# A change to a kernel

A Trainium2 kernel in raw Bass for eight cores. Each change is traced through the code before it is run; then its result is given, and at the end why.

## The inputs

From the reference program:

~~~python
kernel_name = 'mk_seq_postln_d1_jaxref_1024_0c76b8'
def setup_inputs(seed: int = 0):
    np.random.seed(seed)
    _w = jnp.asarray
    def _L0_attn_setup():
        import jax, jax.numpy as jnp
        import numpy as np
        B, S, D = (4, 2048, 1024)
        DK, DV = (1024, 1024)
        key = jax.random.key(seed)
        ks = jax.random.split(key, 5)
        x = jax.random.normal(ks[0], (B, S, D), dtype=jnp.float32)
        scale = 1.0 / np.sqrt(D)
        Wq = jax.random.normal(ks[1], (D, DK), dtype=jnp.float32) * scale
        Wk = jax.random.normal(ks[2], (D, DK), dtype=jnp.float32) * scale
        Wv = jax.random.normal(ks[3], (D, DV), dtype=jnp.float32) * scale
        Wo = jax.random.normal(ks[4], (DV, DV), dtype=jnp.float32) * (1.0 / np.sqrt(DV))
        return {'x': x, 'Wq': Wq, 'Wk': Wk, 'Wv': Wv, 'Wo': Wo}
    _L0_attn_in = _L0_attn_setup()
    def _L0_ffn_setup():
        import jax, jax.numpy as jnp
        import numpy as np
        EMBED_DIM = 1024
        HIDDEN_DIM = 4096
        NUM_EXPERTS = 8
        TOP_K = 2
        key = jax.random.key(seed)
        ks = jax.random.split(key, 4)
        std1 = float(np.sqrt(2.0 / EMBED_DIM))
        std2 = float(np.sqrt(2.0 / HIDDEN_DIM))
        x = jax.random.normal(ks[0], (1, 2048, EMBED_DIM), dtype=jnp.float32)
        w_router = jax.random.normal(ks[1], (EMBED_DIM, NUM_EXPERTS), dtype=jnp.float32) * 0.02
        w1 = jax.random.normal(ks[2], (NUM_EXPERTS, EMBED_DIM, HIDDEN_DIM), dtype=jnp.float32) * std1
        b1 = jnp.zeros((NUM_EXPERTS, HIDDEN_DIM), dtype=jnp.float32)
        w2 = jax.random.normal(ks[3], (NUM_EXPERTS, HIDDEN_DIM, EMBED_DIM), dtype=jnp.float32) * std2
        b2 = jnp.zeros((NUM_EXPERTS, EMBED_DIM), dtype=jnp.float32)
        return {'x': x, 'w_router': w_router, 'w1': w1, 'b1': b1, 'w2': w2, 'b2': b2}
    _L0_ffn_in = _L0_ffn_setup()
    _d = {
        "L0_attn_x": _L0_attn_in["x"],
        "L0_attn_Wq": _L0_attn_in["Wq"],
        "L0_attn_Wk": _L0_attn_in["Wk"],
        "L0_attn_Wv": _L0_attn_in["Wv"],
        "L0_attn_Wo": _L0_attn_in["Wo"],
        "L0_ffn_w_router": _L0_ffn_in["w_router"],
        "L0_ffn_w1": _L0_ffn_in["w1"],
        "L0_ffn_b1": _L0_ffn_in["b1"],
        "L0_ffn_w2": _L0_ffn_in["w2"],
        "L0_ffn_b2": _L0_ffn_in["b2"],
    }
    _x0 = _d["L0_attn_x"]
    _d["L0_attn_x"] = jax.random.normal(jax.random.fold_in(jax.random.key(seed), 1), (8, 4096, 1024), dtype=_x0.dtype)
    del _x0
    return _d
~~~

## The kernel

This version passes the check below. Parts that the changes do not touch are left out, as marked.

~~~python
import numpy as np
import ml_dtypes
import concourse.bass as bass
import concourse.mybir as mybir
from concourse.bass_utils import run_bass_kernel_spmd
F32 = mybir.dt.float32
BF16 = mybir.dt.bfloat16
U32 = mybir.dt.uint32
AF = mybir.ActivationFunctionType
ALU = mybir.AluOpType
AX = mybir.AxisListType
S = 4096
DM = 1024
DH = 4096
NE = 8
DC = DM // 128
HC = DH // 128
NT = S // 128
NG = NT // 2
NEG = -1.0e30
EPS = 1e-5
STAGES = [(12, 4), (8, 2), (7, 1)]
NS = sum(n for n, _ in STAGES)
NBIG = STAGES[0][0]
CONV_FLIGHT = 4
def blocks_of(qt):
    return qt // 4 + 1
def blocks_before(qt):
    return sum(blocks_of(t) for t in range(qt))
def strips_of(g):
    return g // 2 + 1
def strips_before(g):
    return sum(strips_of(i) for i in range(g))
def build_nc():
    nc = bass.Bass("TRN2", target_bir_lowering=False)
    T, V, A, G, SP = nc.tensor, nc.vector, nc.scalar, nc.gpsimd, nc.sync
    def dram_in(name, shape):
        return nc.dram_tensor(name, shape, F32, kind="ExternalInput").ap()
    def dram(name, shape, dt):
        return nc.dram_tensor(name, shape, dt, kind="Internal").ap()
    x_h = dram_in("x", [S, DM])
    wq_h = dram_in("wq", [DM, DM])
    wk_h = dram_in("wk", [DM, DM])
    wv_h = dram_in("wv", [DM, DM])
# ... lines 45 to 48 left out
    w2_h = dram_in("w2", [NE, DH, DM])
    b2_h = dram_in("b2", [NE, DM])
    y_h = nc.dram_tensor("y", [S, DM], F32, kind="ExternalOutput").ap()
    w1t = [dram(f"w1t{i}", [NE * 128, DC * 1024], BF16) for i in range(4)]
    w2t = [dram(f"w2t{i}", [NE * 128, 4 * DM], BF16) for i in range(8)]
    g_h = dram("gq", [NG, 128, DC, 256], BF16)
    x1_h = dram("x1_dram", [S, DM], BF16)
    list_h = dram("places", [NE * S, 2], U32)
    og_h = dram("og", [2 * S, DM], BF16)
    f32 = np.float32
    ar = np.arange
# ... lines 60 to 65 left out
    sacc_c = nc.inline_tensor(np.tile(32.0 * ar(8), (128, 1)).astype(ml_dtypes.bfloat16), "saccc")
# ... lines 67 to 71 left out
    rows = lambda v: np.tile(np.asarray(v, f32).reshape(1, -1), (128, 1))
    parts = [
# ... lines 74 to 82 left out
        ("p4", (128.0 * ar(4)[None, :] + ar(128)[:, None]).astype(f32)),
        ("p", ar(128)[:, None].astype(f32)),
        ("eps", np.full((128, 1), EPS, f32)),
        ("pw1", (ar(4)[:, None] + 512.0 * ar(8)[None, :]).reshape(1, 32) + 4.0 * ar(128)[:, None]),
    ]
    at, col = {}, 0
    for n, a in parts:
        at[n] = slice(col, col + a.shape[1])
        col += a.shape[1]
    cst_c = nc.inline_tensor(np.concatenate([a.astype(f32) for _, a in parts], 1), "cstc")
    def sem(name):
        return nc.alloc_semaphore(name)
    def sbt(name, shape, dt):
        return nc.alloc_sbuf_tensor(name, shape, dt)
# ... lines 97 to 99 left out
    before = sbt("before", [128, 128], BF16)
    ones = sbt("ones", [128, 128], BF16)
    cst = sbt("cst", [128, col], F32)
# ... lines 103 to 125 left out
    def attention_memory():
        with nc.sbuf_tensor("x_tm", [128, NT, DM], BF16) as x_tm, \
                nc.sbuf_tensor("xT", [128, 8, DC, 512], BF16) as xT, \
                nc.sbuf_tensor("wvo", [128, DC, DM], BF16) as wvo:
            def prep():
                with nc.sbuf_tensor("wa", [128, DC, DM], BF16) as wa, \
                        nc.sbuf_tensor("wk_raw", [128, DC, DM], BF16) as wk_raw, \
                        nc.sbuf_tensor("wqT", [128, DC, DM], BF16) as wqT:
                    return wa, wk_raw, wqT
            def loop():
                with nc.sbuf_tensor("row", [128, 3, S], BF16) as row, \
                        nc.sbuf_tensor("pT", [128, 2, 4, 256], BF16) as pT, \
                        nc.sbuf_tensor("gq_sb", [128, 2, DC, 256], BF16) as gq, \
                        nc.sbuf_tensor("uT", [128, DC, 256], BF16) as uT, \
                        nc.sbuf_tensor("xr32", [128, 2, DM], F32) as xr32, \
                        nc.sbuf_tensor("x1t", [128, 2, DM], BF16) as x1t, \
                        nc.sbuf_tensor("x1T", [128, 2, DC, 128], BF16) as x1T:
                    return row, pT, gq, uT, xr32, x1t, x1T
            return x_tm, xT, wvo, prep(), loop()
    x_tm, xT, wvo, prep_mem, loop_mem = attention_memory()
    wa, wk_raw, wqT = prep_mem
    row, pT, gq, uT, xr32, x1t, x1T = loop_mem
    def flat(ap):
        return ap.rearrange("p a b c -> p (a b c)")
    wv_raw = flat(xT[:, 2:4]).rearrange("p (a b) -> p a b", b=DM)
# ... lines 151 to 153 left out
    b2cut = wvo[0:8, 2:5, :]
    wkT = x_tm[:, 16:24, :]
    b1raw = x_tm[0:8, 24:32, :].rearrange("p a b -> p (a b)").bitcast(F32)
    gst = wk_raw[:].rearrange("p a b -> p (a b)").rearrange("p (s c t) -> p s c t", s=2, c=DC)
    def expert_memory():
        with nc.sbuf_tensor("hT", [128, HC, 512], BF16) as hT, \
                nc.sbuf_tensor("w1_sb", [128, 4, DC, 1024], BF16) as w1, \
                nc.sbuf_tensor("w2_sb", [128, 8, 4, DM], BF16) as w2, \
                nc.sbuf_tensor("idx", [128, NS, 4], U32) as idx, \
                nc.sbuf_tensor("lst", [128, NS, 4, 2], U32) as lst, \
                nc.sbuf_tensor("widx", [128, NS], U32) as widx, \
                nc.sbuf_tensor("w1idx", [128, NBIG, 4, DC], U32) as w1idx, \
                nc.sbuf_tensor("ohj", [128, NS, NE], F32) as ohj, \
                nc.sbuf_tensor("b1x", [128, HC, NE], F32) as b1x, \
                nc.sbuf_tensor("b1j", [128, 2, HC], F32) as b1j, \
                nc.sbuf_tensor("xr_sb", [128, 4, DM], BF16) as xr, \
                nc.sbuf_tensor("xgT", [128, DC, 512], BF16) as xgT, \
                nc.sbuf_tensor("orow", [128, 4, DM], BF16) as orow, \
                nc.sbuf_tensor("wT", [24, S], BF16) as wT:
            return hT, w1, w2, idx, lst, widx, w1idx, ohj, b1x, b1j, xr, xgT, orow, wT
    (hT, w1, w2, idx, lst, widx, w1idx, ohj, b1x, b1j, xr, xgT, orow, wT) = expert_memory()
    scratch = hT[:].rearrange("p a b -> p (a b)").bitcast(F32)
    scol = 0
    def cut(*shape):
        nonlocal scol
        n = int(np.prod(shape))
        ap = scratch[:, scol:scol + n]
        scol += n
        if len(shape) == 2:
            ap = ap.rearrange("p (a b) -> p a b", b=shape[1])
        return ap
# ... lines 185 to 202 left out
    mt_e = cut(NS + 1)
# ... lines 204 to 206 left out
    mt_same = cut(NS)
    mt_w = cut(NS)
    mt_w1 = cut(NBIG, 32)
    mt_w24 = cut(NT * 12).bitcast(BF16).rearrange("p (t e) -> p t e", e=24)
    NCB = 4
    cbuf = w1[:].rearrange("p a b c -> p (a b c)")
    c_x1 = cbuf[:, 0:NCB * DM].rearrange("p (a b) -> p a b", b=DM)
# ... lines 214 to 216 left out
    bS = nc.alloc_psum_tensor("bS", [128, 2, 512], F32)
    bT = nc.alloc_psum_tensor("bT", [128, 512], F32)
    bR = nc.alloc_psum_tensor("bR", [128, 512], F32)
    bU = nc.alloc_psum_tensor("bU", [128, 4, 512], F32)
# ... lines 221 to 227 left out
    s_w = {n: sem(f"{n}_in") for n in ("wq", "wk", "wv", "wo")}
# ... lines 229 to 232 left out
    s_mm = sem("pe_prep_product")
    s_mmA = sem("act_prep_product_out")
    s_mmV = sem("dve_prep_product_out")
    s_gst = [sem(f"g_out{i}") for i in range(2)]
    s_gq = [sem(f"g_in{i}") for i in range(2)]
    s_b1 = sem("pe_b1_transposed")
    s_b1v = sem("dve_b1_out")
    s_b2v = sem("dve_b2_cut")
    s_bo = sem("biases_out")
    s_S = sem("pe_scores")
# ... lines 243 to 267 left out
    s_conv2 = [sem(f"w2_converted{i}") for i in range(CONV_FLIGHT)]
# ... lines 269 to 281 left out
    s_w2 = [sem(f"w2_in{i}") for i in range(8)]
# ... lines 283 to 298 left out
    TR = ([("wq", c) for c in range(8)] + [("wk", c) for c in range(8)] +
          [("wv", c) for c in range(8)] + [("x", t) for t in range(NT)])
    MM = ([("a", c, h) for c in range(8) for h in range(2)] +
# ... lines 302 to 305 left out
    def copied(count, even):
        return (count + 1) // 2 if even else count // 2
    def tr_source(k):
        kind, c = k
        if kind == "x":
            return lambda d: x_tm[:, c, d * 128:(d + 1) * 128]
        src = {"wq": wa, "wk": wk_raw, "wv": wv_raw}[kind]
        return lambda d: src[:, c, d * 128:(d + 1) * 128]
    def tr_target(k):
        kind, c = k
        if kind == "x":
            return xT[:, c // 4, :, (c % 4) * 128:(c % 4 + 1) * 128]
        dst = {"wq": wqT, "wk": wkT, "wv": wvT}[kind]
        return dst[:, :, c * 128:(c + 1) * 128]
    def mm_target(k):
        kind, c, h = k
        if kind == "g":
            return gst[:, c % 2, h, :]
        return {"a": wa, "vo": wvo}[kind][:, c, h * 512:(h + 1) * 512]
    tiles = [m for n, m in STAGES for _ in range(n)]
    tiles_before = [sum(tiles[:i]) for i in range(NS + 1)]
    def pe_program():
        def transposes(k):
            i = tr_at[k]
            if i >= 4:
                T.wait_ge(s_trA if i % 2 == 0 else s_trV, copied(i - 3, i % 2 == 0))
            src = tr_source(k)
            for d in range(8):
                ins = T.transpose(bU16[:, i % 4, d * 128:(d + 1) * 128], src(d), eye[:])
            ins.then_inc(s_tr, 1)
        def product(k, left, right):
            i = mm_at[k]
            if i >= 2:
                T.wait_ge(s_mmA if i % 2 == 0 else s_mmV, copied(i - 1, i % 2 == 0))
            for d in range(DC):
                ins = T.matmul(bS[:, i % 2, :], left(d), right(d), start=(d == 0),
                               stop=(d == DC - 1))
            ins.then_inc(s_mm, 1)
        def all_copied(count):
            T.wait_ge(s_trA, copied(count, True))
            T.wait_ge(s_trV, copied(count, False))
        def all_products_out(count):
            T.wait_ge(s_mmA, copied(count, True))
            T.wait_ge(s_mmV, copied(count, False))
# ... lines 350 to 430 left out
        def x1_transposes(qt):
            T.wait_ge(s_x1, qt + 1)
            if qt % 2 == 0:
                T.wait_ge(s_pos, qt // 2)
            else:
                T.wait_ge(s_R1a, qt)
            for d in range(DC):
                ins = T.transpose(bR16[:, d * 128:(d + 1) * 128],
                                  x1t[:, qt % 2, d * 128:(d + 1) * 128], eye[:])
            ins.then_inc(s_R1, 1)
        def logits(g):
            T.wait_ge(s_R1a, 2 * g + 2)
            for t in range(2):
                for d in range(DC):
                    ins = T.matmul(bR[:, t * 8:(t + 1) * 8], x1T[:, t, d, :], wr_sb[:, d, :],
                                   start=(d == 0), stop=(d == DC - 1))
            ins.then_inc(s_R2, 1)
        def ranks(g):
            T.wait_ge(s_sel, g + 1)
            for t in range(2):
                o = bR[:, 16 + t * 8:24 + t * 8]
                T.matmul(o, before[:], sel[:, t, :], start=True, stop=False)
                if t:
                    T.matmul(o, ones[:], sel[:, 0, :], start=False, stop=False)
                ins = T.matmul(o, ones[:], sacc[:], start=False, stop=True)
            ins.then_inc(s_R3, 1)
        def attention_out(g):
            T.wait_ge(s_Ua, g + 1)
            T.wait_ge(s_Uv, g + 1)
            for t in range(2):
                for h in range(2):
                    for d in range(DC):
                        ins = T.matmul(bU[:, 2 * t + h, :], uT[:, d, t * 128:(t + 1) * 128],
                                       wvo[:, d, h * 512:(h + 1) * 512], start=(d == 0),
                                       stop=(d == DC - 1))
                ins.then_inc(s_O, 1)
# ... lines 467 to 502 left out
        def rows_transposes(k, i):
            m = tiles_before[k] + i
            if i == 0:
                T.wait_ge(s_xr, 16 * tiles_before[k + 1])
            if m >= 1:
                T.wait_ge(s_Xv, m)
            for d in range(DC):
                ins = T.transpose(bX16[:, d * 128:(d + 1) * 128],
                                  xr[:, i, d * 128:(d + 1) * 128], eye[:])
            ins.then_inc(s_X, 1)
# ... lines 513 to 526 left out
        def expert_out(k, i):
# ... lines 528 to 530 left out
            for c in range(HC):
                if i == 0:
                    T.wait_ge(s_gelu, HC * k + c + 1)
                    if c % 4 == 0:
                        T.wait_ge(s_w2[c // 4], 16 * (k + 1))
                for h in range(2):
                    ins = T.matmul(bU[:, 2 * (m % 2) + h, :], hT[:, c, i * 128:(i + 1) * 128],
                                   w2[:, c // 4, c % 4, h * 512:(h + 1) * 512],
# ... lines 539 to 546 left out
        for k in range(NS):
            hidden(k)
            for i in range(tiles[k]):
                if k + 1 < NS and i < tiles[k + 1]:
                    rows_transposes(k + 1, i)
                expert_out(k, i)
        T.wait_ge(s_Fv, tiles_before[NS])
        for t in range(NT):
            T.wait_ge(s_cx[t % NCB], 32 * (t // NCB + 1))
# ... lines 556 to 566 left out
    def w1_count(k):
        return 16 * (DC * min(k + 1, NBIG) + max(0, k + 1 - NBIG))
    def dve_program():
        vv = 0
        def own(ins):
            nonlocal vv
            ins.then_inc(s_own, 1)
            vv += 1
            V.wait_ge(s_own, vv)
        V.wait_ge(s_const, 16 * 9)
        V.wait_ge(s_b1, 1)
        V.tensor_copy(out=b1T[:].rearrange("p a b -> p (a b)"), in_=bT[:, 0:HC * NE]).then_inc(s_b1v, 1)
        own(V.tensor_copy(out=b2cut[:, 0, :], in_=b2raw))
        own(V.tensor_sub(b2raw, b2raw, b2cut[:, 0, :]))
        own(V.tensor_copy(out=b2cut[:, 1, :], in_=b2raw))
        own(V.tensor_sub(b2raw, b2raw, b2cut[:, 1, :]))
        V.tensor_copy(out=b2cut[:, 2, :], in_=b2raw).then_inc(s_b2v, 1)
        def copy_transposes(k):
            i = tr_at[k]
            if i % 2 == 1:
                V.wait_ge(s_tr, i + 1)
                V.tensor_copy(out=tr_target(k),
                              in_=bU16[:, i % 4, :].rearrange("p (a b) -> p a b", b=128)
                              ).then_inc(s_trV, 1)
        def product_out(k):
            i = mm_at[k]
            if i % 2 == 1:
                V.wait_ge(s_mm, i + 1)
                if i == 17:
                    V.wait_ge(s_bo, 16 * 3)
                if k[0] != "g":
                    V.tensor_copy(out=mm_target(k), in_=bS[:, i % 2, :]).then_inc(s_mmV, 1)
                else:
                    if k[1] >= 2 and k[2] == 1:
                        V.wait_ge(s_gst[k[1] % 2], 32 * (k[1] // 2))
                    V.tensor_scalar_mul(mm_target(k), bS[:, i % 2, :], 1.0 / 32.0
                                        ).then_inc(s_mmV, 1)
        for k in TR[:16]:
# ... lines 605 to 616 left out
        def scores_out(qt):
            nb = blocks_of(qt)
            r = row[:, qt % 3, :]
            m = mx[:, qt % 2, :]
            if qt >= 2:
                V.wait_ge(s_max, qt - 1)
            for b in range(nb):
                i = blocks_before(qt) + b
                w = min(512, (qt + 1) * 128 - b * 512)
                V.wait_ge(s_S, i + 1)
                V.tensor_scalar(out=r[:, b * 512:b * 512 + w], in0=bS[:, i % 2, 0:w],
                                scalar1=0.0, scalar2=None, op0=ALU.add, op1=ALU.max,
                                accum_out=m[:, b:b + 1]).then_inc(s_Sv, 1)
            V.wait_ge(s_Sv, blocks_before(qt + 1))
            V.tensor_reduce(out=nm[:, qt % 4:qt % 4 + 1], in_=m[:, 0:nb], axis=AX.X, op=ALU.max,
                            negate=True).then_inc(s_max, 1)
        def sum_out(g):
            V.wait_ge(s_PV, strips_before(g + 1))
            V.tensor_copy(out=uT[:, 4:8, :].rearrange("p a b -> p (a b)"),
                          in_=bU[:, 2:4, :].rearrange("p a b -> p (a b)")).then_inc(s_Uv, 1)
# ... lines 637 to 652 left out
        def positions(g):
            V.wait_ge(s_R3, g + 1)
            rk = bR[:, 16:32].rearrange("p (a b) -> p a b", b=8)
            V.tensor_tensor(out=tmp[:, :, 0, :], in0=oh[:, :, 0, :], in1=rk, op=ALU.mult)
            own(V.tensor_tensor(out=tmp[:, :, 1, :], in0=oh[:, :, 1, :], in1=rk, op=ALU.mult))
            own(V.tensor_reduce(out=posf[:], in_=tmp[:], axis=AX.X, op=ALU.add))
            own(V.tensor_copy(out=pos[:, 2 * g:2 * g + 2, :], in_=posf[:]))
            own(V.tensor_add(sacc[:], sacc[:], sel[:, 0, :]))
            V.tensor_add(sacc[:], sacc[:], sel[:, 1, :]).then_inc(s_pos, 1)
        def weights(g):
            V.wait_ge(s_p8, g + 1)
            own(V.tensor_reduce(out=sm[:, 0:2], in_=p8[:], axis=AX.X, op=ALU.add))
            own(V.reciprocal(sm[:, 2:4], sm[:, 0:2]))
            w = wts[:, 2 * g:2 * g + 2, :]
            own(V.tensor_tensor(out=w, in0=p8[:, :, 0:2],
                                in1=sm[:, 2:4].unsqueeze(2).to_broadcast([128, 2, 2]), op=ALU.mult))
            own(V.tensor_tensor(out=tmp[:].rearrange("p a b c -> p (a b) c"),
                                in0=oh[:].rearrange("p a b c -> p (a b) c"),
                                in1=w.rearrange("p a b -> p (a b)").unsqueeze(2)
                                .to_broadcast([128, 4, 8]), op=ALU.mult))
            own(V.tensor_add(w8[:, 2 * g:2 * g + 2, :], tmp[:, :, 0, :], tmp[:, :, 1, :]))
        def layer_norm(g):
            for t in range(2):
# ... lines 676 to 679 left out
                V.scalar_tensor_tensor(
                    out=xr32[:, t, :], in0=bU[:, 2 * t:2 * t + 2, :].rearrange("p a b -> p (a b)"),
                    scalar=sm[:, 0:1], in1=xr32[:, t, :], op0=ALU.mult,
                    op1=ALU.add).then_inc(s_Ov, 1)
                V.wait_ge(s_Ov, qt + 1)
                V.bn_stats(bst[:, t, 0:6], xr32[:, t, 0:512])
                own(V.bn_stats(bst[:, t, 6:12], xr32[:, t, 512:1024]))
                V.bn_aggr(mv[:, t, :], bst[:, t, :]).then_inc(s_var, 1)
            for t in range(2):
# ... lines 689 to 693 left out
                V.tensor_scalar(out=x1t[:, qt % 2, :], in0=xr32[:, t, :],
                                scalar1=mv[:, t, 0:1], scalar2=rstd[:, t, 1:2],
                                op0=ALU.subtract, op1=ALU.mult).then_inc(s_x1, 1)
        V.wait_ge(s_gst[0], 16 * 8)
        V.wait_ge(s_gst[1], 16 * 8)
        scores_out(0)
        scores_out(1)
        for g in range(NG + 1):
            if g + 1 < NG:
                scores_out(2 * g + 2)
            if g < NG:
# ... lines 705 to 715 left out
            if g < NG:
                layer_norm(g)
        def bc(ap, n):
            return ap.unsqueeze(1).to_broadcast([128, n, ap.shape[-1]])
        V.tensor_scalar(out=lst[:].rearrange("p a b c -> p (a b c)"),
# ... lines 721 to 726 left out
        V.tensor_copy(out=mt_cnt, in_=bR[:, 0:8])
        own(V.tensor_tensor(out=mt_n, in0=bR[:, 0:8], in1=cst[:, at["base"]][:, 0:8],
                            op=ALU.subtract))
        own(V.tensor_tensor(out=mt_T, in0=mt_n.unsqueeze(2).to_broadcast([128, 8, 32]),
                            in1=bc(cst[:, at["thr"]], 8), op=ALU.is_ge))
        own(V.tensor_reduce(out=mt_left, in_=mt_T, axis=AX.X, op=ALU.add))
        def by_class(ap):
            return ap.rearrange("p (a b) -> p a b", b=8)
        j0 = 0
        for stage, (n, m) in enumerate(STAGES):
# ... lines 737 to 784 left out
            own(V.tensor_scalar_mul(mt_same[:, js], mt_same[:, js], 1.0e6))
            own(V.tensor_add(mt_w[:, js], mt_w[:, js], mt_same[:, js]))
            V.tensor_copy(out=widx[:, js], in_=mt_w[:, js])
            own(V.tensor_tensor(out=oe, in0=ohj[:, js, :], in1=bc(mt_cnt, n), op=ALU.mult))
            V.tensor_reduce(out=mt_end[:, js], in_=oe, axis=AX.X, op=ALU.add)
            own(V.scalar_tensor_tensor(out=mt_base[:, js], in0=cst[:, at["j"]][:, 0:n],
                                       scalar=128.0 * m, in1=mt_base[:, js], op0=ALU.mult,
# ... lines 792 to 829 left out
        def slot_bias(k):
            if k >= 1:
                V.wait_ge(s_b1j, k)
            own(V.tensor_tensor(out=b1x[:], in0=b1T[:],
                                in1=ohj[:, k, :].unsqueeze(1).to_broadcast([128, HC, 8]),
                                op=ALU.mult))
            if k >= 2:
                V.wait_ge(s_gelu, HC * (k - 1))
            V.tensor_reduce(out=b1j[:, k % 2, :], in_=b1x[:], axis=AX.X,
                            op=ALU.add).then_inc(s_b1j, 1)
        def rows_out(k, i):
            V.wait_ge(s_X, tiles_before[k] + i + 1)
            V.tensor_copy(out=xgT[:, :, i * 128:(i + 1) * 128],
                          in_=bX16.rearrange("p (a b) -> p a b", b=128)).then_inc(s_Xv, 1)
        def expert_rows(k, i):
            m = tiles_before[k] + i
            V.wait_ge(s_F, m + 1)
            if m >= 4:
                V.wait_ge(s_og[m % 4], 16 * (m // 4))
            V.tensor_copy(out=orow[:, m % 4, :],
                          in_=bU[:, 2 * (m % 2):2 * (m % 2) + 2, :].rearrange("p a b -> p (a b)")
                          ).then_inc(s_Fv, 1)
# ... lines 852 to 875 left out
    def act_program():
        def copy_transposes(k):
            i = tr_at[k]
            if i % 2 == 0:
                A.wait_ge(s_tr, i + 1)
                A.copy(out=tr_target(k),
                       in_=bU16[:, i % 4, :].rearrange("p (a b) -> p a b", b=128)
                       ).then_inc(s_trA, 1)
        def product_out(k):
            i = mm_at[k]
            if i % 2 == 0:
                A.wait_ge(s_mm, i + 1)
                if i == 16:
                    A.wait_ge(s_bo, 16 * 3)
                if k[0] != "g":
                    A.copy(out=mm_target(k), in_=bS[:, i % 2, :]).then_inc(s_mmA, 1)
                else:
                    if k[1] >= 2 and k[2] == 0:
                        A.wait_ge(s_gst[k[1] % 2], 32 * (k[1] // 2))
                    A.mul(mm_target(k), bS[:, i % 2, :], 1.0 / 32.0).then_inc(s_mmA, 1)
        for k in TR[:16]:
            copy_transposes(k)
        for k in MM[:16]:
            product_out(k)
# ... lines 900 to 905 left out
                copy_transposes(("x", t))
            for n in range(DC):
                product_out(("g", b, n))
        def row_exp(qt):
            n = (qt + 1) * 128
            A.wait_ge(s_max, qt + 1)
            A.activation(out=row[:, qt % 3, 0:n], in_=row[:, qt % 3, 0:n], func=AF.Exp,
                         bias=nm[:, qt % 4:qt % 4 + 1],
                         accum_out=lsum[:, qt % 4:qt % 4 + 1]).then_inc(s_exp, 1)
        def strip_out(g, s):
# ... lines 916 to 921 left out
            if s < strips_of(g) - 1:
                A.copy(out=dst, in_=bT16).then_inc(s_Ta, 1)
            else:
                e = (n - 1) * 256
                A.copy(out=dst[:, 0:e], in_=bT16[:, 0:e])
                A.copy(out=dst[:, e + 128:e + 256], in_=bT16[:, e + 128:e + 256]).then_inc(s_Ta, 1)
        def sum_out(g):
            A.wait_ge(s_PV, strips_before(g + 1))
            A.copy(out=uT[:, 0:4, :].rearrange("p a b -> p (a b)"),
                   in_=bU[:, 0:2, :].rearrange("p a b -> p (a b)")).then_inc(s_Ua, 1)
        def x1T_out(qt):
            A.wait_ge(s_R1, qt + 1)
            A.copy(out=x1T[:, qt % 2], in_=bR16.rearrange("p (a b) -> p a b", b=128)
                   ).then_inc(s_R1a, 1)
        def norms(g):
            for t in range(2):
                qt = 2 * g + t
                A.wait_ge(s_var, qt + 1)
                A.activation(out=rstd[:, t, 0:1], in_=mv[:, t, 1:2], func=AF.Ln,
                             bias=cst[:, at["eps"]]).then_inc(s_ln, 1)
                A.wait_ge(s_ln, qt + 1)
                A.activation(out=rstd[:, t, 1:2], in_=rstd[:, t, 0:1], func=AF.Exp,
                             scale=-0.5).then_inc(s_rstd, 1)
        row_exp(0)
        row_exp(1)
        for g in range(NG + 1):
            if g >= 1:
                x1T_out(2 * g - 2)
            n = strips_of(g) if g < NG else 0
            half = n // 2
# ... lines 952 to 970 left out
        A.copy(out=wT[:], in_=bU16[0:24].rearrange("p a b -> p (a b)")).then_inc(s_wTa, 1)
# ... lines 972 to 990 left out
    def c_norm(t):
        b = t % 2
        A.wait_ge(s_cvar, t + 1)
        A.activation(out=rstd[:, b, 0:1], in_=mv[:, b, 1:2], func=AF.Ln,
                     bias=cst[:, at["eps"]]).then_inc(s_cln, 1)
        A.wait_ge(s_cln, t + 1)
        A.activation(out=rstd[:, b, 1:2], in_=rstd[:, b, 0:1], func=AF.Exp,
                     scale=-0.5).then_inc(s_crstd, 1)
    def pool_program():
        G.dma_start(out=wr_sb[:], in_=wr_h.rearrange("(c p) e -> p c e", p=128)).then_inc(s_wr, 16)
        for n, src, dst in (("wq", wq_h, wa[:]), ("wk", wk_h, wk_raw[:]), ("wv", wv_h, wv_raw),
                            ("wo", wo_h, wo_raw)):
            G.dma_start(out=dst, in_=src.rearrange("(c p) n -> p c n", p=128)).then_inc(s_w[n], 16)
        for b in range(8):
            if b == 4:
                G.wait_ge(s_mm, 16)
                G.wait_ge(s_b1, 1)
            G.dma_start(out=x_tm[:, 4 * b:4 * b + 4, :],
                        in_=x_h[512 * b:512 * b + 512, :].rearrange("(c p) d -> p c d", p=128)
                        ).then_inc(s_x[b], 16)
        def convert_w2(i):
            e, q = i // 8, i % 8
            if i >= CONV_FLIGHT:
                G.wait_ge(s_conv2[i % CONV_FLIGHT], 16 * (i // CONV_FLIGHT))
            G.dma_start(out=w2t[q][e * 128:(e + 1) * 128, :].rearrange("p (c d) -> p c d", d=DM),
                        in_=w2_h[e, q * 512:(q + 1) * 512, :].rearrange("(c p) d -> p c d", p=128)
                        ).then_inc(s_conv2[i % CONV_FLIGHT], 16)
        def convert_w1(i):
            e, q = i // 4, i % 4
            if i >= 2:
                G.wait_ge(s_conv1[i % 2], 16 * (i // 2))
            G.dma_start(out=w1t[q][e * 128:(e + 1) * 128, :].rearrange("p (c h) -> p c h", h=1024),
                        in_=w1_h[e][:, q * 1024:(q + 1) * 1024].rearrange("(c p) h -> p c h", p=128)
                        ).then_inc(s_conv1[i % 2], 16)
        work = [14 + 5 * (g + 1) for g in range(NG)]
        G.wait_ge(s_none, 32)
        G.wait_ge(s_mm, len(MM))
        done = 0
        for g in range(NG):
            upto = min(64, int(68 * sum(work[:g + 1]) / sum(work)))
            for i in range(done, upto):
                convert_w2(i)
            done = upto
            G.wait_ge(s_pos, g + 1)
            for t in range(2):
                qt = 2 * g + t
                for k in range(2):
                    G.indirect_dma_start(
                        out=list_h, out_offset=bass.IndirectOffsetOnAxis(ap=pos[:, qt, k:k + 1], axis=0),
                        in_=tok[:, qt, k, :], in_offset=None).then_inc(s_place, 16)
        for i in range(CONV_FLIGHT):
            G.wait_ge(s_conv2[i], 16 * len(range(i, 64, CONV_FLIGHT)))
        G.wait_ge(s_place, 16 * 2 * NT)
        for i in range(2):
            G.wait_ge(s_x1o[i], 16 * NG)
        G.wait_ge(s_meta, 1)
        w1_rows = w1_h.rearrange("e d (q h) -> (e d q) h", q=4)
        last_place = G.to_reg(NE * S - 1)
        last_token = G.to_reg(S - 1)
        last_out = G.to_reg(2 * S - 1)
        last_w1 = G.to_reg(NE * DM * 4 - 1)
        last_w = G.to_reg(NE * 128 - 1)
        def list_in(k):
            for i in range(tiles[k]):
                G.indirect_dma_start(
                    out=lst[:, k, i, :], out_offset=None, in_=list_h,
                    in_offset=bass.IndirectOffsetOnAxis(ap=idx[:, k, i:i + 1], axis=0),
                    bounds_check=last_place, oob_is_err=False).then_inc(s_lst[k % 2], 16)
        def rows_in(k):
            G.wait_ge(s_lst[k % 2], 16 * sum(tiles[q] for q in range(k % 2, k + 1, 2)))
            if k >= 1:
                G.wait_ge(s_X, tiles_before[k])
            for i in range(tiles[k]):
                G.indirect_dma_start(
                    out=xr[:, i, :], out_offset=None, in_=x1_h,
                    in_offset=bass.IndirectOffsetOnAxis(ap=lst[:, k, i, 0:1], axis=0),
                    bounds_check=last_token, oob_is_err=False).then_inc(s_xr, 16)
        def w1_in(k, q):
            if k >= 1:
                G.wait_ge(s_h, HC * (k - 1) + 8 * (q + 1))
            if k < NBIG:
                for c in range(DC):
                    G.indirect_dma_start(
                        out=w1[:, q, c, :], out_offset=None, in_=w1_rows,
                        in_offset=bass.IndirectOffsetOnAxis(ap=w1idx[:, k, q, c:c + 1], axis=0),
                        bounds_check=last_w1, oob_is_err=False).then_inc(s_w1[q], 16)
            else:
                G.indirect_dma_start(
                    out=w1[:, q].rearrange("p a b -> p (a b)"), out_offset=None, in_=w1t[q],
                    in_offset=bass.IndirectOffsetOnAxis(ap=widx[:, k:k + 1], axis=0),
                    bounds_check=last_w, oob_is_err=False).then_inc(s_w1[q], 16)
        def w2_in(k):
            for q in range(8):
                if k >= 1:
                    if q < 7:
                        G.wait_ge(s_w2f, 7 * (k - 1) + q + 1)
                    else:
                        G.wait_ge(s_F, tiles_before[k])
                G.indirect_dma_start(
                    out=w2[:, q].rearrange("p a b -> p (a b)"), out_offset=None, in_=w2t[q],
                    in_offset=bass.IndirectOffsetOnAxis(ap=widx[:, k:k + 1], axis=0),
                    bounds_check=last_w, oob_is_err=False).then_inc(s_w2[q], 16)
        def rows_back(k):
            for i in range(tiles[k]):
                m = tiles_before[k] + i
                G.wait_ge(s_Fv, m + 1)
                G.indirect_dma_start(
                    out=og_h, out_offset=bass.IndirectOffsetOnAxis(ap=lst[:, k, i, 1:2], axis=0),
                    in_=orow[:, m % 4, :], in_offset=None,
                    bounds_check=last_out, oob_is_err=False).then_inc(s_og[m % 4], 16)
        list_in(0)
        w1_in(0, 0)
# ... lines 1103 to 1127 left out
    def sp_program():
        for dst, src in ((eye, eye_c), (eye8, eye8_c), (tri, tri_c), (before, before_c),
                         (ones, ones_c), (sacc, sacc_c), (cst, cst_c)):
            SP.dma_start(out=dst[:], in_=src.ap()).then_inc(s_const, 16)
        SP.dma_start(out=tok[:].rearrange("p a b c -> p (a b c)"), in_=tok_c.ap()
                     ).then_inc(s_none, 16)
        SP.dma_start(out=list_h.rearrange("(p n) k -> p (n k)", p=128), in_=none_c.ap()
                     ).then_inc(s_none, 16)
        SP.dma_start(out=b1raw, in_=b1_h).then_inc(s_const, 16)
        SP.dma_start(out=b2raw, in_=b2_h).then_inc(s_const, 16)
        SP.wait_ge(s_b2v, 1)
        for i in range(3):
            SP.dma_start(out=b2s[8 * i:8 * i + 8, :], in_=b2cut[:, i, :]).then_inc(s_bo, 16)
        for b in range(8):
            SP.wait_ge(s_mmA, copied(mm_at[("g", b, 7)] + 1, True))
            SP.wait_ge(s_mmV, copied(mm_at[("g", b, 7)] + 1, False))
            for h in range(2):
                SP.dma_start(out=g_h[2 * b + h], in_=gst[:, b % 2, :, h * 256:(h + 1) * 256]
                             ).then_inc(s_gst[b % 2], 16)
        SP.wait_ge(s_gst[0], 16 * 8)
        SP.wait_ge(s_gst[1], 16 * 8)
        def g_in(g):
            if g >= 2:
                SP.wait_ge(s_S, blocks_before(2 * g - 2))
            SP.dma_start(out=gq[:, g % 2], in_=g_h[g]).then_inc(s_gq[g % 2], 16)
        def x32_in(qt):
            if qt >= 2:
                SP.wait_ge(s_x1, qt - 1)
            SP.dma_start(out=xr32[:, qt % 2, :], in_=x_h[qt * 128:(qt + 1) * 128, :]
                         ).then_inc(s_x32[qt % 2], 16)
        def x1_out(qt):
            SP.wait_ge(s_x1, qt + 1)
            SP.dma_start(out=x1_h[qt * 128:(qt + 1) * 128, :], in_=x1t[:, qt % 2, :]
                         ).then_inc(s_x1o[qt % 2], 16)
        SP.wait_ge(s_mm, len(MM))
        g_in(0)
        g_in(1)
        x32_in(0)
        x32_in(1)
        for g in range(NG):
            if g + 2 < NG:
                g_in(g + 2)
            for t in range(2):
                qt = 2 * g + t
                x1_out(qt)
                if qt + 2 < NT:
                    x32_in(qt + 2)
        SP.wait_ge(s_h, HC * NS)
        for i in range(4):
            SP.wait_ge(s_og[i], 16 * len(range(i, tiles_before[NS], 4)))
        def c_in(t):
            b = t % NCB
            if t >= NCB:
                SP.wait_ge(s_C, t - NCB + 1)
            SP.dma_start(out=c_x1[:, b, :], in_=x1_h[t * 128:(t + 1) * 128, :]
                         ).then_inc(s_cx[b], 16)
            SP.dma_start(out=c_ab[:, b], in_=og_h[t * 256:(t + 1) * 256, :]
                         .rearrange("(p k) d -> p k d", k=2)).then_inc(s_cx[b], 16)
# ... lines 1186 to 1201 left out
def kernel(L0_attn_x, L0_attn_Wq, L0_attn_Wk, L0_attn_Wv, L0_attn_Wo,
           L0_ffn_w_router, L0_ffn_w1, L0_ffn_b1, L0_ffn_w2, L0_ffn_b2):
    B = L0_attn_x.shape[0]
# ... lines 1205 to 1224 left out
~~~

## The check

Each version is built for the chip and then run in the instruction-level simulator with its race detector on. The run must end, and the outputs must be finite and agree with the reference within bounds. A version can fail by a data race, a semaphore race, a deadlock, NaN or inf, wrong values, a read of memory that it has not written, or a refusal by the build. The simulator fills memory that was never written with NaN and refuses most reads of bytes that still belong to an earlier tile. The race detector takes semaphore waits and drains, with what follows from them, as order. Queue order serves between TensorE's matmuls and transposes, except in the row-tile case below; on another engine it does not order a compute instruction's write after an earlier compute instruction's read, whatever the distance. It also counts as data races, when nothing orders them, two engines on one PSUM bank and 32-partition quadrant, reads included; two matmuls from different row tiles of one tiling mode into one bank and quadrant; and two Pool instructions in which different Q7 cores both read or both write the same 16 partitions, the cores being counted from each operand's start partition. A wait on an engine's compute instruction covers its earlier compute instructions. Most reads of SBUF or PSUM bytes last written under another tensor's name are refused, padding included.

## Change 1, to the kernel above

~~~diff
--- before.py
+++ after.py
@@ -22,7 +22,9 @@
 STAGES = [(12, 4), (8, 2), (7, 1)]
 NS = sum(n for n, _ in STAGES)
 NBIG = STAGES[0][0]
-CONV_FLIGHT = 4
+W2KEEP = 7
+NW2D = HC - 4 * W2KEEP
+CONV_FLIGHT = 3
 def blocks_of(qt):
     return qt // 4 + 1
 def blocks_before(qt):
@@ -50,7 +52,7 @@
     b2_h = dram_in("b2", [NE, DM])
     y_h = nc.dram_tensor("y", [S, DM], F32, kind="ExternalOutput").ap()
     w1t = [dram(f"w1t{i}", [NE * 128, DC * 1024], BF16) for i in range(4)]
-    w2t = [dram(f"w2t{i}", [NE * 128, 4 * DM], BF16) for i in range(8)]
+    w2t = [dram(f"w2t{i}", [NE * 128, 4 * DM], BF16) for i in range(W2KEEP)]
     g_h = dram("gq", [NG, 128, DC, 256], BF16)
     x1_h = dram("x1_dram", [S, DM], BF16)
     list_h = dram("places", [NE * S, 2], U32)
@@ -83,6 +85,7 @@
         ("p4", (128.0 * ar(4)[None, :] + ar(128)[:, None]).astype(f32)),
         ("p", ar(128)[:, None].astype(f32)),
         ("eps", np.full((128, 1), EPS, f32)),
+        ("pw2", (128.0 * ar(4 * W2KEEP, HC)[None, :] + ar(128)[:, None]).astype(f32)),
         ("pw1", (ar(4)[:, None] + 512.0 * ar(8)[None, :]).reshape(1, 32) + 4.0 * ar(128)[:, None]),
     ]
     at, col = {}, 0
@@ -129,22 +132,22 @@
                 nc.sbuf_tensor("wvo", [128, DC, DM], BF16) as wvo:
             def prep():
                 with nc.sbuf_tensor("wa", [128, DC, DM], BF16) as wa, \
-                        nc.sbuf_tensor("wk_raw", [128, DC, DM], BF16) as wk_raw, \
-                        nc.sbuf_tensor("wqT", [128, DC, DM], BF16) as wqT:
-                    return wa, wk_raw, wqT
+                        nc.sbuf_tensor("wkq", [128, 2 * DC, DM], BF16) as wkq:
+                    return wa, wkq
             def loop():
                 with nc.sbuf_tensor("row", [128, 3, S], BF16) as row, \
                         nc.sbuf_tensor("pT", [128, 2, 4, 256], BF16) as pT, \
-                        nc.sbuf_tensor("gq_sb", [128, 2, DC, 256], BF16) as gq, \
                         nc.sbuf_tensor("uT", [128, DC, 256], BF16) as uT, \
                         nc.sbuf_tensor("xr32", [128, 2, DM], F32) as xr32, \
                         nc.sbuf_tensor("x1t", [128, 2, DM], BF16) as x1t, \
-                        nc.sbuf_tensor("x1T", [128, 2, DC, 128], BF16) as x1T:
-                    return row, pT, gq, uT, xr32, x1t, x1T
+                        nc.sbuf_tensor("x1T", [128, 2, DC, 128], BF16) as x1T, \
+                        nc.sbuf_tensor("gq_sb", [128, 2, DC, 256], BF16) as gq:
+                    return row, pT, uT, xr32, x1t, x1T, gq
             return x_tm, xT, wvo, prep(), loop()
     x_tm, xT, wvo, prep_mem, loop_mem = attention_memory()
-    wa, wk_raw, wqT = prep_mem
-    row, pT, gq, uT, xr32, x1t, x1T = loop_mem
+    wa, wkq = prep_mem
+    row, pT, uT, xr32, x1t, x1T, gq = loop_mem
+    wk_raw, wqT = wkq[:, 0:DC, :], wkq[:, DC:2 * DC, :]
     def flat(ap):
         return ap.rearrange("p a b c -> p (a b c)")
     wv_raw = flat(xT[:, 2:4]).rearrange("p (a b) -> p a b", b=DM)
@@ -154,7 +157,7 @@
     b2cut = wvo[0:8, 2:5, :]
     wkT = x_tm[:, 16:24, :]
     b1raw = x_tm[0:8, 24:32, :].rearrange("p a b -> p (a b)").bitcast(F32)
-    gst = wk_raw[:].rearrange("p a b -> p (a b)").rearrange("p (s c t) -> p s c t", s=2, c=DC)
+    gst = wkq[:].rearrange("p a b -> p (a b)").rearrange("p (s c t) -> p s c t", s=4, c=DC)
     def expert_memory():
         with nc.sbuf_tensor("hT", [128, HC, 512], BF16) as hT, \
                 nc.sbuf_tensor("w1_sb", [128, 4, DC, 1024], BF16) as w1, \
@@ -163,6 +166,7 @@
                 nc.sbuf_tensor("lst", [128, NS, 4, 2], U32) as lst, \
                 nc.sbuf_tensor("widx", [128, NS], U32) as widx, \
                 nc.sbuf_tensor("w1idx", [128, NBIG, 4, DC], U32) as w1idx, \
+                nc.sbuf_tensor("w2idx", [128, NS, NW2D], U32) as w2idx, \
                 nc.sbuf_tensor("ohj", [128, NS, NE], F32) as ohj, \
                 nc.sbuf_tensor("b1x", [128, HC, NE], F32) as b1x, \
                 nc.sbuf_tensor("b1j", [128, 2, HC], F32) as b1j, \
@@ -170,8 +174,8 @@
                 nc.sbuf_tensor("xgT", [128, DC, 512], BF16) as xgT, \
                 nc.sbuf_tensor("orow", [128, 4, DM], BF16) as orow, \
                 nc.sbuf_tensor("wT", [24, S], BF16) as wT:
-            return hT, w1, w2, idx, lst, widx, w1idx, ohj, b1x, b1j, xr, xgT, orow, wT
-    (hT, w1, w2, idx, lst, widx, w1idx, ohj, b1x, b1j, xr, xgT, orow, wT) = expert_memory()
+            return hT, w1, w2, idx, lst, widx, w1idx, w2idx, ohj, b1x, b1j, xr, xgT, orow, wT
+    (hT, w1, w2, idx, lst, widx, w1idx, w2idx, ohj, b1x, b1j, xr, xgT, orow, wT) = expert_memory()
     scratch = hT[:].rearrange("p a b -> p (a b)").bitcast(F32)
     scol = 0
     def cut(*shape):
@@ -207,6 +211,7 @@
     mt_same = cut(NS)
     mt_w = cut(NS)
     mt_w1 = cut(NBIG, 32)
+    mt_w2 = cut(NS, NW2D)
     mt_w24 = cut(NT * 12).bitcast(BF16).rearrange("p (t e) -> p t e", e=24)
     NCB = 4
     cbuf = w1[:].rearrange("p a b c -> p (a b c)")
@@ -233,7 +238,7 @@
     s_mm = sem("pe_prep_product")
     s_mmA = sem("act_prep_product_out")
     s_mmV = sem("dve_prep_product_out")
-    s_gst = [sem(f"g_out{i}") for i in range(2)]
+    s_gst = [sem(f"g_out{i}") for i in range(4)]
     s_gq = [sem(f"g_in{i}") for i in range(2)]
     s_b1 = sem("pe_b1_transposed")
     s_b1v = sem("dve_b1_out")
@@ -320,7 +325,7 @@
     def mm_target(k):
         kind, c, h = k
         if kind == "g":
-            return gst[:, c % 2, h, :]
+            return gst[:, c % 4, h, :]
         return {"a": wa, "vo": wvo}[kind][:, c, h * 512:(h + 1) * 512]
     tiles = [m for n, m in STAGES for _ in range(n)]
     tiles_before = [sum(tiles[:i]) for i in range(NS + 1)]
@@ -532,7 +537,7 @@
                 if i == 0:
                     T.wait_ge(s_gelu, HC * k + c + 1)
                     if c % 4 == 0:
-                        T.wait_ge(s_w2[c // 4], 16 * (k + 1))
+                        T.wait_ge(s_w2[c // 4], 16 * (k + 1) * (1 if c // 4 < W2KEEP else 4))
                 for h in range(2):
                     ins = T.matmul(bU[:, 2 * (m % 2) + h, :], hT[:, c, i * 128:(i + 1) * 128],
                                    w2[:, c // 4, c % 4, h * 512:(h + 1) * 512],
@@ -597,8 +602,8 @@
                 if k[0] != "g":
                     V.tensor_copy(out=mm_target(k), in_=bS[:, i % 2, :]).then_inc(s_mmV, 1)
                 else:
-                    if k[1] >= 2 and k[2] == 1:
-                        V.wait_ge(s_gst[k[1] % 2], 32 * (k[1] // 2))
+                    if k[1] >= 4 and k[2] == 1:
+                        V.wait_ge(s_gst[k[1] % 4], 32 * (k[1] // 4))
                     V.tensor_scalar_mul(mm_target(k), bS[:, i % 2, :], 1.0 / 32.0
                                         ).then_inc(s_mmV, 1)
         for k in TR[:16]:
@@ -694,10 +699,10 @@
                 V.tensor_scalar(out=x1t[:, qt % 2, :], in0=xr32[:, t, :],
                                 scalar1=mv[:, t, 0:1], scalar2=rstd[:, t, 1:2],
                                 op0=ALU.subtract, op1=ALU.mult).then_inc(s_x1, 1)
-        V.wait_ge(s_gst[0], 16 * 8)
-        V.wait_ge(s_gst[1], 16 * 8)
         scores_out(0)
         scores_out(1)
+        for i in range(4):
+            V.wait_ge(s_gst[i], 32 * 2)
         for g in range(NG + 1):
             if g + 1 < NG:
                 scores_out(2 * g + 2)
@@ -785,6 +790,14 @@
             own(V.tensor_scalar_mul(mt_same[:, js], mt_same[:, js], 1.0e6))
             own(V.tensor_add(mt_w[:, js], mt_w[:, js], mt_same[:, js]))
             V.tensor_copy(out=widx[:, js], in_=mt_w[:, js])
+            w2j = mt_w2[:, js, :]
+            own(V.scalar_tensor_tensor(
+                out=w2j, in0=mt_e[:, es].unsqueeze(2).to_broadcast([128, n, NW2D]),
+                scalar=float(DH), in1=bc(cst[:, at["pw2"]], n), op0=ALU.mult, op1=ALU.add))
+            own(V.tensor_tensor(out=w2j, in0=w2j,
+                                in1=mt_same[:, js].unsqueeze(2).to_broadcast([128, n, NW2D]),
+                                op=ALU.add))
+            V.tensor_copy(out=w2idx[:, js, :], in_=w2j)
             own(V.tensor_tensor(out=oe, in0=ohj[:, js, :], in1=bc(mt_cnt, n), op=ALU.mult))
             V.tensor_reduce(out=mt_end[:, js], in_=oe, axis=AX.X, op=ALU.add)
             own(V.scalar_tensor_tensor(out=mt_base[:, js], in0=cst[:, at["j"]][:, 0:n],
@@ -890,9 +903,13 @@
                 if k[0] != "g":
                     A.copy(out=mm_target(k), in_=bS[:, i % 2, :]).then_inc(s_mmA, 1)
                 else:
-                    if k[1] >= 2 and k[2] == 0:
-                        A.wait_ge(s_gst[k[1] % 2], 32 * (k[1] // 2))
+                    if k[1] >= 4 and k[2] == 0:
+                        A.wait_ge(s_gst[k[1] % 4], 32 * (k[1] // 4))
                     A.mul(mm_target(k), bS[:, i % 2, :], 1.0 / 32.0).then_inc(s_mmA, 1)
+        def g_in(g):
+            if g >= 2:
+                A.wait_ge(s_S, blocks_before(2 * g - 2))
+            A.dma_start(out=gq[:, g % 2], in_=g_h[g]).then_inc(s_gq[g % 2], 16)
         for k in TR[:16]:
             copy_transposes(k)
         for k in MM[:16]:
@@ -906,6 +923,10 @@
                 copy_transposes(("x", t))
             for n in range(DC):
                 product_out(("g", b, n))
+            if b == 2:
+                A.wait_ge(s_gst[0], 32)
+                g_in(0)
+                g_in(1)
         def row_exp(qt):
             n = (qt + 1) * 128
             A.wait_ge(s_max, qt + 1)
@@ -944,7 +965,11 @@
                              scale=-0.5).then_inc(s_rstd, 1)
         row_exp(0)
         row_exp(1)
+        for i in range(4):
+            A.wait_ge(s_gst[i], 32 * 2)
         for g in range(NG + 1):
+            if g + 2 < NG:
+                g_in(g + 2)
             if g >= 1:
                 x1T_out(2 * g - 2)
             n = strips_of(g) if g < NG else 0
@@ -998,7 +1023,7 @@
                      scale=-0.5).then_inc(s_crstd, 1)
     def pool_program():
         G.dma_start(out=wr_sb[:], in_=wr_h.rearrange("(c p) e -> p c e", p=128)).then_inc(s_wr, 16)
-        for n, src, dst in (("wq", wq_h, wa[:]), ("wk", wk_h, wk_raw[:]), ("wv", wv_h, wv_raw),
+        for n, src, dst in (("wq", wq_h, wa[:]), ("wk", wk_h, wk_raw), ("wv", wv_h, wv_raw),
                             ("wo", wo_h, wo_raw)):
             G.dma_start(out=dst, in_=src.rearrange("(c p) n -> p c n", p=128)).then_inc(s_w[n], 16)
         for b in range(8):
@@ -1009,7 +1034,7 @@
                         in_=x_h[512 * b:512 * b + 512, :].rearrange("(c p) d -> p c d", p=128)
                         ).then_inc(s_x[b], 16)
         def convert_w2(i):
-            e, q = i // 8, i % 8
+            e, q = i // W2KEEP, i % W2KEEP
             if i >= CONV_FLIGHT:
                 G.wait_ge(s_conv2[i % CONV_FLIGHT], 16 * (i // CONV_FLIGHT))
             G.dma_start(out=w2t[q][e * 128:(e + 1) * 128, :].rearrange("p (c d) -> p c d", d=DM),
@@ -1022,12 +1047,12 @@
             G.dma_start(out=w1t[q][e * 128:(e + 1) * 128, :].rearrange("p (c h) -> p c h", h=1024),
                         in_=w1_h[e][:, q * 1024:(q + 1) * 1024].rearrange("(c p) h -> p c h", p=128)
                         ).then_inc(s_conv1[i % 2], 16)
-        work = [14 + 5 * (g + 1) for g in range(NG)]
+        n_conv = NE * W2KEEP
+        work = [160 + 4 * (g + 1) * (g + 2) // 2 + 11 * (g + 1) for g in range(NG)]
         G.wait_ge(s_none, 32)
-        G.wait_ge(s_mm, len(MM))
         done = 0
         for g in range(NG):
-            upto = min(64, int(68 * sum(work[:g + 1]) / sum(work)))
+            upto = min(n_conv, int(n_conv * work[g] / (0.93 * work[-1])))
             for i in range(done, upto):
                 convert_w2(i)
             done = upto
@@ -1039,7 +1064,7 @@
                         out=list_h, out_offset=bass.IndirectOffsetOnAxis(ap=pos[:, qt, k:k + 1], axis=0),
                         in_=tok[:, qt, k, :], in_offset=None).then_inc(s_place, 16)
         for i in range(CONV_FLIGHT):
-            G.wait_ge(s_conv2[i], 16 * len(range(i, 64, CONV_FLIGHT)))
+            G.wait_ge(s_conv2[i], 16 * len(range(i, n_conv, CONV_FLIGHT)))
         G.wait_ge(s_place, 16 * 2 * NT)
         for i in range(2):
             G.wait_ge(s_x1o[i], 16 * NG)
@@ -1049,6 +1074,8 @@
         last_token = G.to_reg(S - 1)
         last_out = G.to_reg(2 * S - 1)
         last_w1 = G.to_reg(NE * DM * 4 - 1)
+        w2_rows = w2_h.rearrange("e h d -> (e h) d")
+        last_w2 = G.to_reg(NE * DH - 1)
         last_w = G.to_reg(NE * 128 - 1)
         def list_in(k):
             for i in range(tiles[k]):
@@ -1086,6 +1113,14 @@
                         G.wait_ge(s_w2f, 7 * (k - 1) + q + 1)
                     else:
                         G.wait_ge(s_F, tiles_before[k])
+                if q >= W2KEEP:
+                    for c in range(4):
+                        n = 4 * (q - W2KEEP) + c
+                        G.indirect_dma_start(
+                            out=w2[:, q, c, :], out_offset=None, in_=w2_rows,
+                            in_offset=bass.IndirectOffsetOnAxis(ap=w2idx[:, k, n:n + 1], axis=0),
+                            bounds_check=last_w2, oob_is_err=False).then_inc(s_w2[q], 16)
+                    continue
                 G.indirect_dma_start(
                     out=w2[:, q].rearrange("p a b -> p (a b)"), out_offset=None, in_=w2t[q],
                     in_offset=bass.IndirectOffsetOnAxis(ap=widx[:, k:k + 1], axis=0),
@@ -1143,13 +1178,9 @@
             SP.wait_ge(s_mmV, copied(mm_at[("g", b, 7)] + 1, False))
             for h in range(2):
                 SP.dma_start(out=g_h[2 * b + h], in_=gst[:, b % 2, :, h * 256:(h + 1) * 256]
-                             ).then_inc(s_gst[b % 2], 16)
-        SP.wait_ge(s_gst[0], 16 * 8)
-        SP.wait_ge(s_gst[1], 16 * 8)
-        def g_in(g):
-            if g >= 2:
-                SP.wait_ge(s_S, blocks_before(2 * g - 2))
-            SP.dma_start(out=gq[:, g % 2], in_=g_h[g]).then_inc(s_gq[g % 2], 16)
+                             ).then_inc(s_gst[b % 4], 16)
+        for i in range(4):
+            SP.wait_ge(s_gst[i], 32 * 2)
         def x32_in(qt):
             if qt >= 2:
                 SP.wait_ge(s_x1, qt - 1)
@@ -1160,13 +1191,9 @@
             SP.dma_start(out=x1_h[qt * 128:(qt + 1) * 128, :], in_=x1t[:, qt % 2, :]
                          ).then_inc(s_x1o[qt % 2], 16)
         SP.wait_ge(s_mm, len(MM))
-        g_in(0)
-        g_in(1)
         x32_in(0)
         x32_in(1)
         for g in range(NG):
-            if g + 2 < NG:
-                g_in(g + 2)
             for t in range(2):
                 qt = 2 * g + t
                 x1_out(qt)
~~~

### Trace

1. The hunks in order.
- Constants: `W2KEEP = 7`, `NW2D = HC - 4 * W2KEEP` = 32 - 28 = 4, `CONV_FLIGHT = 3`.
- `w2t` loses its eighth DRAM tensor, and `cst` gains the four-column part "pw2".
- `wk_raw` and `wqT` become halves of one tensor `wkq` [128, 16, 1024]; `gq_sb` moves to the end of the loop memory.
- `gst` is now a view over all of `wkq` with four slots, s=4.
- `w2idx` [128, 27, 4] and the scratch cut `mt_w2` are new.
- `s_gst` becomes four semaphores, and `mm_target` uses `c % 4`.
- `expert_out` waits 4 times as much on `s_w2[7]`.
- The reuse waits in both `product_out` functions use `k[1] % 4`; Vector's final `s_gst` waits move after `scores_out(1)`.
- Vector computes `w2idx`.
- `g_in` moves from SP to ACT, two calls at b == 2 and one per loop trip.
- Pool: new conversion counts, no `s_mm` wait for `len(MM)` any more, and direct loads of group 7 of w2 from `w2_h`.
- SP: the g stores increment `s_gst[b % 4]`; the final waits cover four semaphores.

2. Shapes of `gst`. `wkq` holds 16 * 1024 = 16384 elements per partition; 4 slots * 8 * 512 = 16384. The view is exact. Slots 0 and 1 are the bytes of `wk_raw`, slots 2 and 3 those of `wqT`. One tensor name covers both, so no read under another name arises here.

3. Does `gq` at its new place overlap live preparation memory when ACT loads it at b == 2? The prep memory is `wa` 16 KiB and `wkq` 32 KiB, offsets 0 to 48 KiB. The loop memory before `gq` is row 24, pT 4, uT 4, xr32 8, x1t 4, x1T 4 = 48 KiB. `gq` takes 48 to 56 KiB, beyond both prep tensors. The early load touches neither.

4. Are the DRAM bytes for `g_in(0)` and `g_in(1)` there? `A.wait_ge(s_gst[0], 32)` needs both stores of b = 0, which write `g_h[0]` and `g_h[1]`. No other increment of `s_gst[0]` comes before the b = 4 stores, and those depend on ACT's later products. The wait has one meaning, and both reads are ordered.

5. Space. The loop total is 56 KiB before and after. Expert memory gains 27 * 4 * 4 = 432 bytes: 32 + 64 + 64 + 4 * 8 KiB plus about 5.4 KiB of small tensors is about 197.4 KiB. Attention needs 64 + 64 + 16 + 56 = 200 KiB in the same nest, so it sets the peak. `cst` grows by 16 bytes. The total of the fixed tensors is partly left out, but growth is small.

6. The g pipeline, written side. `return gst[:, c % 4, h, :]`, with c the block b and h the chunk n.
- b = 0 writes slot 0, b = 1 slot 1, b = 2 slot 2, b = 3 slot 3, b = 4 slot 0 again, b = 7 slot 3.
- Even products go through ACT, odd ones through Vector.
- For b = 4 the first ACT product waits `A.wait_ge(s_gst[0], 32 * 1)` and the first odd product waits likewise on Vector.

7. The g pipeline, read side. The store is
`SP.dma_start(out=g_h[2 * b + h], in_=gst[:, b % 2, :, h * 256:(h + 1) * 256]` followed by the new `.then_inc(s_gst[b % 4], 16)`.
The source index in that first line is a context line and stays `b % 2`. So:
- b = 0: reads slot 0, raises `s_gst[0]` to 32.
- b = 1: reads slot 1, raises `s_gst[1]` to 32.
- b = 2: reads slot 0, raises `s_gst[2]` to 32, although block 2 was written to slot 2.
- b = 3: reads slot 1, raises `s_gst[3]`, although block 3 sits in slot 3.
- b = 6: reads slot 0, where block 4 lies; b = 7 reads slot 1.

8. Does anything order the b = 2 read of slot 0 before the b = 4 write of slot 0? ACT's write at ("g", 4, 0) has waited for `s_mm`, for `s_gst[0]` >= 32, and earlier at b == 2 for the same value. That value is met by the two stores of b = 0. The stores of b = 2 signal `s_gst[2]`, which ACT and Vector first wait on at b = 6, for 32. PE's `product` waits only on `s_mmA` and `s_mmV`, and its transposes on `s_trA` and `s_trV`, so PE carries no knowledge of the b = 2 store. SP's order of issue gives none either: the b = 2 store follows the b = 0 store, and the semaphore counts b = 0 only. The Trainium skill's DMA page states that the full completion increment is the ordering an author has, and that a shared queue orders nothing.
The wait in `product_out` thus covers a different read from the one still in flight. The same gap holds for slot 1: b = 3 reads it, b = 5 overwrites it after `s_gst[1]` >= 32 from b = 1. A DMA read against engine writes to the same SBUF bytes is left unordered.
The lines left out of the ACT preparation loop (900 to 905) stand before `copy_transposes(("x", t))`; a wait there on `s_gst` semaphores is not visible and is not assumed.

9. What values result even if timing is kind? `g_h[4]` and `g_h[5]` receive block 0's product in place of block 2's, and `g_h[6]`, `g_h[7]` block 1's. The scores for those query groups use wrong g rows, so the output would differ as well. Slots 2 and 3 are written and never stored.

10. Remaining places: score rows before the `s_gst` waits. `scores_out(0)` and `scores_out(1)` write row slots 0 and 1, 16 KiB, exactly the bytes of `wa`. Row slot 2 starts at 16 KiB, in `wkq`, and is first written by `scores_out(2)`, after the four waits for 64. Each semaphore counts two blocks of 32, so 64 is the full count.

11. SP's `x32_in(0)` writes bytes 32 to 48 KiB region inside `wkq`, after all four waits for 64. Those waits cover all 16 stores, so they close it.

12. Pool conversions: `n_conv` = 56. work[0] = 160 + 4 + 11 = 175, giving int(56 * 175 / 818.4) = 11; work[15] = 160 + 544 + 176 = 880, giving 60, cut to 56. Every item runs, and `i // 7`, `i % 7` cover 8 experts by 7 groups. The flight waits use 3 semaphores with full counts.

13. Direct w2 loads: group 7 makes four gathers per slot, 64 per k, matching `16 * (k + 1) * 4`. Row numbers e * 4096 + 128 * (28..31) + p stay at or below 32767 and are exact in fp32; repeats gain 1.0e6 and exceed `last_w2`. `mt_same` is scaled under `own` before its use. The loads wait `s_F` before overwriting. This part holds on the printed lines.

14. Weighing: the stale `b % 2` in SP's store against `c % 4` in the writers gives both an unordered read and write on slots 0 and 1 and wrong g blocks. The missing order exists on every schedule and is met during preparation, while values are compared only at the end. The forecast is a data race on `gst` between the b = 2 store and the b = 4 product copies, with wrong values behind it.

Verdict before the run: it fails with a data race (chance of passing: 2 in 100).

### Result

The version failed with a data race.

~~~text
RaceCondition: Single-core race (core 0)
WRITE(wkq) without proper synchronization with prior op READ(wkq) that updates g_out2 to 16, but this WRITE only waited on g_out2 >= 0. The prior op is SDMA packets on HWDGE queue of SP (qSPDynamicHW) engines 0,1,2,3,4,5,6,7,8,9,10,11,12,13,14,15 (#18 on engine 0).
Prior Instruction I-28643 :  SP DMACopy out=[dt.bfloat16@gq_set+1048576:[[256, 1024], [1, 1], [1, 256]]] in=[dt.bfloat16@wkq_set:[[16384, 128], [512, 8], [1, 256]]] queue=qSPDynamicHW mode=Copy oob_is_err=True cce_op=AluOpType.bypass single_packet=False ant_dge_precooked=False  update:S[g_out2]+=16
Current Instruction I-24265 : ACT Activation out=[dt.bfloat16@wkq_set:[[16384, 128], [1, 512]]] in=[dt.float32@bS_set:[[1024, 128], [1, 512]], 0, 0.03125, 0] func=ActivationFunctionType.Identity  update:S[act_prep_product_out]++1
~~~

## Trying a fix

Steps 7 and 8 found this. READ(wkq) is the SP store of block 2, updating g_out2; its address starts at slot 0. The ACT WRITE, which waited on g_out2 >= 0, refills slot 0 for block 4. The store's source index must follow the writers' four slots.

~~~diff
--- before.py
+++ after.py
@@ -1178,5 +1178,5 @@
             SP.wait_ge(s_mmV, copied(mm_at[("g", b, 7)] + 1, False))
             for h in range(2):
-                SP.dma_start(out=g_h[2 * b + h], in_=gst[:, b % 2, :, h * 256:(h + 1) * 256]
+                SP.dma_start(out=g_h[2 * b + h], in_=gst[:, b % 4, :, h * 256:(h + 1) * 256]
                              ).then_inc(s_gst[b % 4], 16)
         for i in range(4):
~~~

Stores now read slot `b % 4`, the slot the products of block b filled and the one `s_gst[b % 4]` guards. Block 4 refills slot 0 after 32, the full count of block 0's two stores, and g_h receives every block. No count or space total changes. What remains is a fault hidden behind the first, in the direct w2 loads, the g loads moved to ACT or left-out lines; the printed waits and index arithmetic there hold, so passing is likely. Chance of passing: 88 in 100.

The patched version passed the check.

The run confirms that with `b % 4` the race is gone and the values are within bounds; the patched version was not run on a chip. The patch cures the fault. It adds no wait and gives up no part of the change: the four slots stay, and so does the overlap they allow. The printed code shows no other index into `gst` that still goes by 2.

## Why change 1 failed

Deciding rule, from the Trainium skill's DMA page: a compute engine's overwrite of an SP store's source needs a wait that covers that store's completion, directly or through another wait. The count of block 0's stores does not cover block 2's.

In the first kernel, writer, source and semaphore all went by 2, so block 4 waited for `s_gst[0]` >= 64, which includes block 2's stores.

A chip would be harmed: by the code, `g_h[4]` and `g_h[5]` take from slot 0, where block 2 is never written, whatever the timing (not run on a chip).

The trace in hindsight. The forecast was right, by the right cause: step 7 saw the stale `b % 2`, step 8 the exact pair.
False words:
- Step 1, "one per loop trip": `if g + 2 < NG` gives 14 loads in 17 trips.
- Step 8, "a shared queue orders nothing": within one queue of one DMA engine, a later packet's write comes after an earlier packet's read. That orders nothing here, where the overwrite comes from ACT and Vector.
- Step 10, "write row slots 0 and 1, 16 KiB, exactly the bytes of `wa`": the two slots span those bytes, but `scores_out(0)` and `scores_out(1)` write only their first 128 and 256 columns, 256 and 512 bytes per partition, still inside `wa`.
- Step 11, "32 to 48 KiB": `x32_in(0)` writes 32 to 36 KiB, still inside `wkq`.

Step 9's wrong blocks follow from the code, not from the message; the patched version lacks them, since the same line removes both faults. Step 13 rests on left-out lines for `mt_e`. The pass bears out, for the simulator, steps 3, 10, 11 and 13 apart from the words named above, and step 8's doubt about the unseen ACT lines is settled by the message.

To carry over. When a change deepens a staging ring, list every index into it (writer, DMA source, increment, reuse wait) and check that all use the new modulus; an unchanged context line beside an edited increment can still hold the old one.
